# A change to a kernel

A Trainium2 kernel in Tile for eight cores. Each change is traced through the code before it is run; then its result is given, and at the end why.

## The inputs

From the reference program:

~~~python
kernel_name = 'mk_xattn_ffn_d1_seqx_r4_02fcbf'
~~~

The reference program's inputs, by name, type and shape, before any split over the cores:

~~~text
x: bfloat16 [8, 256, 256]
ctx_1024: bfloat16 [8, 77, 256]
L0_xattn_wq: bfloat16 [256, 1024]
L0_xattn_wk: bfloat16 [256, 1024]
L0_xattn_wv: bfloat16 [256, 1024]
L0_xattn_wo: bfloat16 [1024, 256]
L0_xattn_bo: bfloat16 [256]
L0_xattn_w1: bfloat16 [256, 1024]
L0_xattn_b1: bfloat16 [1024]
L0_xattn_w2: bfloat16 [1024, 256]
L0_xattn_b2: bfloat16 [256]
L0_xattn_ln1_g: bfloat16 [256]
L0_xattn_ln1_b: bfloat16 [256]
L0_xattn_ln2_g: bfloat16 [256]
L0_xattn_ln2_b: bfloat16 [256]
L0_ffn_router_weight: bfloat16 [16, 256]
L0_ffn_e_bias: bfloat16 [16]
L0_ffn_gate_w: bfloat16 [16, 128, 256]
L0_ffn_up_w: bfloat16 [16, 128, 256]
L0_ffn_down_w: bfloat16 [16, 256, 128]
L0_ffn_sh_gate_w: bfloat16 [256, 256]
L0_ffn_sh_up_w: bfloat16 [256, 256]
L0_ffn_sh_down_w: bfloat16 [256, 256]
~~~

## The kernel

This version passes the check below.

~~~python
from concourse import mybir
from concourse.libnrt import (
    PhysicalAddress,
    get_dma_mask_from_physical,
    logical_to_physical_core_id,
)
BF = mybir.dt.bfloat16
F32 = mybir.dt.float32
ACT = mybir.ActivationFunctionType
ALU = mybir.AluOpType
AX = mybir.AxisListType
EPS = 1e-5
NK = 77
def input_shard_spec():
    return {
        "x": (("core_a", "core_b", "hbm"), None, None),
        "ctx_1024": (("core_a", "core_b", "hbm"), None, None),
    }
def kernel(tc, ins, outs):
    nc = tc.nc
    out = outs[0]
    full = lambda v: v[tuple(slice(None) for _ in v.shape)]
    x, ctx = full(ins["x"]), full(ins["ctx_1024"])
    W = {k[len("L0_xattn_"):]: full(v) for k, v in ins.items() if k.startswith("L0_xattn_")}
    Fw = {k[len("L0_ffn_"):]: full(v) for k, v in ins.items() if k.startswith("L0_ffn_")}
    with tc.sbuf_pool(name="const", bufs=1) as cp, tc.sbuf_pool(name="work", bufs=1) as wp, \
            tc.sbuf_pool(name="rot", bufs=4) as rp, tc.psum_pool(name="ps", bufs=7) as pp, \
            tc.psum_pool(name="pw", bufs=1) as pw:
        T = range(2)
        v, s, g, pe = nc.vector, nc.scalar, nc.gpsimd, nc.tensor
        Eng = mybir.EngineType
        def ps(shape, dt=F32, name="ps"):
            return pp.tile(shape, dt, name=name, tag="ps")
        def wtile(shape, dt, name):
            return wp.tile(shape, dt, name=name)
        xt = wtile([128, 2, 256], BF, "xt")
        ct = wtile([NK, 256], BF, "ct")
        rows = [cp.tile([128, 128], BF, name=f"rows{i}") for i in T]
        wk, wq, wv, w1 = (wtile([128, 2, 1024], BF, n) for n in ("wk", "wq", "wv", "w1"))
        wo, w2 = (wtile([128, 8, 256], BF, n) for n in ("wo", "w2"))
        def row(eng, w, dst):
            eng.dma_start(out=dst, in_=w.rearrange("(a p) -> a p", p=128))
        def wload(eng, w, t):
            eng.dma_start(out=t[:], in_=w.rearrange("(a p) n -> p a n", p=128))
        brow = cp.tile([128, 512], BF, name="brow")
        for r in rows:
            v.memset(r[:], 0.0)
        v.memset(brow[:, 0:256], 0.0)
        s.dma_start(out=ct[:], in_=ctx[0])
        nc.sync.dma_start(out=xt[:], in_=x[0].rearrange("(p t) d -> p t d", t=2))
        row(s, W["ln1_b"], rows[0][2:4])
        row(nc.sync, W["ln1_g"], rows[0][0:2])
        s.dma_start(out=brow[0:1, 0:256], in_=W["bo"].unsqueeze(0))
        for w, t in (("wk", wk), ("wq", wq), ("wv", wv), ("wo", wo), ("w1", w1), ("w2", w2)):
            wload(nc.sync, W[w], t)
        b1r = cp.tile([128, 128], BF, name="b1r")
        v.memset(brow[:, 256:512], 0.0)
        v.memset(b1r[:], 0.0)
        eb = wtile([128, 16], BF, "eb")
        row(nc.sync, W["ln2_g"], rows[1][0:2])
        row(nc.sync, W["ln2_b"], rows[1][2:4])
        row(nc.sync, W["b1"], b1r[0:8])
        nc.sync.dma_start(out=brow[0:1, 256:512], in_=W["b2"].unsqueeze(0))
        nc.sync.dma_start(out=eb[:], in_=Fw["e_bias"].unsqueeze(0).to_broadcast([128, 16]))
        gT = wtile([128, 2, 18 * 128], BF, "gT")
        uT = wtile([128, 2, 18 * 128], BF, "uT")
        dT = wtile([128, 18 * 256], BF, "dT")
        rwT = wtile([128, 2, 16], BF, "rwT")
        gw = Fw["gate_w"].rearrange("e i h -> (e i) h")
        uw = Fw["up_w"].rearrange("e i h -> (e i) h")
        nc.sync.dma_start_transpose(out=rwT[:], in_=Fw["router_weight"])
        nc.sync.dma_start_transpose(out=gT[:, :, 2048:], in_=Fw["sh_gate_w"])
        nc.sync.dma_start_transpose(out=uT[:, :, 2048:], in_=Fw["sh_up_w"])
        for h in range(2):
            c = slice(h * 1024, (h + 1) * 1024)
            nc.sync.dma_start_transpose(out=gT[:, :, c], in_=gw[c])
            nc.sync.dma_start_transpose(out=uT[:, :, c], in_=uw[c])
        nc.sync.dma_start_transpose(out=dT[:, 4096:].rearrange("p (a b) -> p a b", a=2), in_=Fw["sh_down_w"])
        nc.sync.dma_start_transpose(out=dT[:, 0:4096].unsqueeze(1), in_=Fw["down_w"].rearrange("e h i -> (e h) i"))
        sched = tc.manual_schedule(engines={Eng.PE, Eng.Activation, Eng.Pool, Eng.DVE})
        sched.__enter__()
        ones = cp.tile([128, 128], BF, name="ones")
        v.memset(ones[:], 1.0)
        ident = cp.tile([128, 128], BF, name="ident")
        g.memset(ident[:], 0.0)
        g.affine_select(out=ident[:], in_=ident[:], compare_op=ALU.not_equal, fill=1.0, base=0,
                        pattern=[[-1, 128]], channel_multiplier=1)
        vf1 = cp.tile([128, 4], F32, name="vf1")
        vf2 = cp.tile([128, 4], F32, name="vf2")
        identf = cp.tile([128, 128], F32, name="identf")
        g.tensor_copy(identf[:], ident[:])
        epst = cp.tile([128, 2], F32, name="epst")
        v.memset(epst[:, 0:1], EPS)
        v.memset(epst[:, 1:2], EPS * EPS)
        mt = cp.tile([128, 8, 128], BF, name="mt")
        v.memset(mt[:], 0.0)
        rn = cp.tile([128, 2, 16], BF, name="rn")
        sel = cp.tile([128, 8, 16], BF, name="sel")
        v.memset(sel[:], 0.0)
        self_ = sel[:].rearrange("p a b -> p (a b)")
        v.memset(self_[0:64, 0:127:18], 1.0)
        v.memset(self_[64:128, 1:128:18], 1.0)
        tie = cp.tile([128, 16], F32, name="tie")
        warm = pw.tile([128, 256], F32, name="warm", tag="w")
        def fill(n):
            for _ in range(n):
                pe.matmul(warm[:, 0:128], ones[:], ones[:], start=True, stop=True)
        def stats(mv, src, npart):
            st = rp.tile([128, 6], F32, name="st")
            v.bn_stats(st[0:npart], src)
            return lambda: v.bn_aggr(mv, st[0:npart])
        def transposed(src, npart, pool=pp, tag="ps"):
            pt = pool.tile([128, 2, 128], BF, name="pt", tag=tag)
            for kt in range(2):
                pe.transpose(pt[:, kt, 0:npart], src[0:npart, kt * 128:(kt + 1) * 128], ident[0:npart, 0:npart])
            return pt
        def columns(dst, r):
            p = ps([128, 128], BF)
            pe.transpose(p[:], r[:], ident[:])
            v.tensor_copy(dst[:], p[:, 0:4])
        def affine(dst, pt, vf, n):
            for kt in range(2):
                v.tensor_scalar(dst[:, kt, :], pt[:, kt, 0:n], vf[:, kt:kt + 1], vf[:, 2 + kt:3 + kt],
                                op0=ALU.mult, op1=ALU.add)
        def affine_s(dst, pt, vf, n):
            for kt in range(2):
                s.activation(dst[:, kt, :], pt[:, kt, 0:n], ACT.Identity, scale=vf[:, kt:kt + 1],
                             bias=vf[:, 2 + kt:3 + kt])
        mvc = wtile([128, 2], F32, "mvc")
        mvx = wtile([128, 2, 2], F32, "mvx")
        sdc, rc = wtile([128, 1], F32, "sdc"), wtile([128, 1], F32, "rc")
        sdx, rx = wtile([128, 2, 2], F32, "sdx"), wtile([128, 2, 2], F32, "rx")
        fill(25)
        a0 = stats(mvx[:, 0, :], xt[:, 0, :], 128)
        ac = stats(mvc[0:NK], ct[:], NK)
        ac()
        s.activation(sdc[0:NK], mvc[0:NK, 1:2], ACT.Sqrt, bias=epst[0:NK, 0:1])
        a1 = stats(mvx[:, 1, :], xt[:, 1, :], 128)
        a0()
        a1()
        s.activation(sdx[:, 1, :], mvx[:, :, 1], ACT.Sqrt, bias=epst[:, 1:2], scale=1.0 + EPS)
        s.activation(sdx[:, 0, :], mvx[:, :, 1], ACT.Sqrt, bias=epst[:, 0:1])
        kz = wtile([128, 256], BF, "kz")
        v.reciprocal(rc[0:NK], sdc[0:NK])
        v.tensor_scalar(kz[0:NK], ct[:], mvc[0:NK, 0:1], rc[0:NK], op0=ALU.subtract, op1=ALU.mult)
        columns(vf1, rows[0])
        fill(7)
        knT = wtile([128, 2, NK], BF, "knT")
        pk = transposed(kz, NK)
        v.reciprocal(rx[:], sdx[:])
        qnT = wtile([128, 2, 256], BF, "qnT")
        affine_s(knT[:], pk, vf1, NK)
        fill(3)
        pq, xq = {}, {}
        for t in T:
            qz = wtile([128, 256], BF, f"qz{t}")
            v.tensor_scalar(qz[:], xt[:, t, :], mvx[:, t, 0:1], rx[:, 1, t:t + 1], op0=ALU.subtract, op1=ALU.mult)
            pq[t] = transposed(qz, 128)
            fill(4)
        for t in T:
            affine(qnT[:, :, t * 128:(t + 1) * 128], pq[t], vf1, 128)
            xq[t] = wtile([128, 256], F32, f"xq{t}")
            g.tensor_scalar(xq[t][:], xt[:, t, :], mvx[:, t, 0:1], rx[:, 0, t:t + 1], op0=ALU.subtract, op1=ALU.mult)
        def proj(w, h):
            p = ps([128, 512])
            for kt in range(2):
                pe.matmul(p[0:NK, :], knT[:, kt, :], w[:, kt, h * 512:(h + 1) * 512], start=kt == 0, stop=kt == 1)
            return p
        heads = lambda ap: ap.rearrange("p (h d) -> p h d", d=64)
        kss, kr = wtile([128, 16], F32, "kss"), wtile([128, 16], F32, "kr")
        kn, vsb = wtile([128, 16, 64], BF, "kn"), wtile([128, 1024], BF, "vsb")
        ksq = wtile([128, 8, NK], BF, "ksq")
        for h in T:
            p = ps([128, 4, NK])
            for j in range(4):
                m = 4 * h + j
                for kt in range(2):
                    pe.matmul(p[:, j, :], wk[:, kt, m * 128:(m + 1) * 128], knT[:, kt, :], start=kt == 0, stop=kt == 1)
            s.activation(ksq[:, 4 * h:4 * h + 4], p[:], ACT.Square)
        qsb, qsq, qn = (wtile([128, 8, 256], BF, n) for n in ("qsb", "qsq", "qn"))
        def qproj(i):
            p = ps([128, 2, 256])
            for j in range(2):
                m = i * 2 + j
                for kt in range(2):
                    pe.matmul(p[:, j, :], wq[:, kt, m * 128:(m + 1) * 128], qnT[:, kt, :], start=kt == 0, stop=kt == 1)
            s.copy(qsb[:, 2 * i:2 * i + 2], p[:])
        def qsquare(eng, i):
            c = slice(2 * i, 2 * i + 2)
            eng.tensor_mul(qsq[:, c], qsb[:, c], qsb[:, c])
        def kscale(h):
            v.tensor_tensor(kn[0:NK, h * 8:h * 8 + 8], heads(pk[h][0:NK]),
                            kr[0:NK, h * 8:h * 8 + 8].unsqueeze(2).to_broadcast([NK, 8, 64]), op=ALU.mult)
        def vproj(h):
            p = proj(wv, h)
            s.copy(vsb[0:NK, h * 512:(h + 1) * 512], p[0:NK])
        res = {}
        def residual(t):
            res[t] = ps([128, 256], name=f"res{t}")
            pe.matmul(res[t][:], identf[:], xq[t][:], start=True, stop=False)
            pe.matmul(res[t][:], ones[:], brow[:, 0:256], start=False, stop=False)
        pk = {h: proj(wk, h) for h in T}
        kp = ps([128, 16])
        for m in range(8):
            pe.matmul(kp[0:NK, :], ksq[:, m, :], sel[:, m, :], start=m == 0, stop=m == 7)
        v.tensor_scalar_max(kss[0:NK], kp[0:NK], 1e-24)
        v.reciprocal(kss[0:NK], kss[0:NK])
        qproj(0)
        qsquare(g, 0)
        s.activation(kr[0:NK], kss[0:NK], ACT.Sqrt)
        kscale(0)
        qproj(1)
        qsquare(g, 1)
        kscale(1)
        qproj(2)
        qsquare(v, 2)
        qproj(3)
        qsquare(v, 3)
        vproj(0)
        residual(0)
        vproj(1)
        residual(1)
        sp, rnb, qss = {}, {}, wtile([128, 2, 16], F32, "qss")
        for t in T:
            sp[t] = ps([128, 16])
            for m in range(8):
                pe.matmul(sp[t][:], qsq[:, m, t * 128:(t + 1) * 128], sel[:, m, :], start=m == 0, stop=m == 7)
            v.tensor_scalar_max(qss[:, t], sp[t][:], 1e-24)
            v.reciprocal(qss[:, t], qss[:, t])
            s.activation(rn[:, t, :], qss[:, t], ACT.Sqrt)
            rnb[t] = wtile([128, 16, 64], BF, f"rnb{t}")
            v.tensor_copy(rnb[t][:], rn[:, t, :].unsqueeze(2).to_broadcast([128, 16, 64]))
        knf = kn[:].rearrange("p h d -> p (h d)")
        def mtile(i):
            mp = ps([128, 4, 128])
            for j in range(4):
                c = slice((i * 4 + j) * 128, (i * 4 + j + 1) * 128)
                pe.matmul(mp[:, j, :], vsb[0:NK, c], knf[0:NK, c], start=True, stop=True)
            copy = (v.tensor_copy, s.copy)[i]
            copy(mt[0:64, i * 4:i * 4 + 4, 0:64], mp[0:64, :, 0:64])
            copy(mt[64:128, i * 4:i * 4 + 4, 64:128], mp[64:128, :, 64:128])
        mtile(0)
        mtile(1)
        wf = wtile([128, 8, 256], BF, "wf")
        def wfold(i):
            fp = ps([128, 2, 256])
            for j in range(2):
                pe.matmul(fp[:, j, :], mt[:, i * 2 + j, :], wo[:, i * 2 + j, :], start=True, stop=True)
            s.copy(wf[:, 2 * i:2 * i + 2, :], fp[:])
        def qscale(t, i):
            p = ps([128, 4, 128], BF)
            for j in range(4):
                m = i * 4 + j
                pe.transpose(p[:, j, :], rnb[t][:, 2 * m:2 * m + 2, :].rearrange("p a b -> p (a b)"), ident[:])
            c = (slice(None), slice(4 * i, 4 * i + 4), slice(t * 128, (t + 1) * 128))
            v.tensor_mul(qn[c], p[:], qsb[c])
        def attn(t):
            for m in range(8):
                pe.matmul(res[t][:], qn[:, m, t * 128:(t + 1) * 128], wf[:, m, :], start=False, stop=m == 7)
        nhalf = cp.tile([128, 1], F32, name="nhalf")
        g.memset(nhalf[:], -0.5)
        every = [[wtile([128, 4, 256], BF, f"every{t}{i}") for i in range(2)] for t in T]
        for e in every[0] + every[1]:
            g.memset(e[:], 0.0)
        for i in range(16):
            g.memset(tie[:, i:i + 1], -i * 1e-30)
        def ln_stats(src):
            mv = rp.tile([128, 2], F32, name="mv")
            stats(mv[:], src, 128)()
            ri = rp.tile([128, 1], F32, name="ri")
            v.tensor_scalar_add(ri[:], mv[:, 1:2], EPS)
            g.tensor_tensor(ri[:], ri[:], nhalf[:], op=ALU.pow)
            return mv, ri
        def ln_apply(src, name, mv, ri, *where):
            z = wtile([128, 256], BF, name)
            v.tensor_scalar(z[:], src[:], mv[:, 0:1], ri[:], op0=ALU.subtract, op1=ALU.mult)
            return transposed(z, 128, *where)
        def mlp_bias(t):
            pg = []
            for i in range(2):
                p = ps([128, 4, 128])
                pe.matmul(p[:], b1r[:], ident[:, 4 * i:4 * i + 4].unsqueeze(2).to_broadcast([128, 4, 128]),
                          start=True, stop=False)
                pg.append(p)
            return pg
        def mlp_norm(t, pt):
            xnT = wtile([128, 2, 128], BF, f"xnT{t}")
            affine(xnT[:], pt, vf2, 128)
            return xnT
        def mlp_in(t, i):
            p = pg[t][i]
            for j in range(4):
                m = i * 4 + j
                for kt in range(2):
                    pe.matmul(p[:, j, :], w1[:, kt, m * 128:(m + 1) * 128], xnT[t][:, kt, :],
                              start=False, stop=j == 3 and kt == 1)
            s.activation(hT[t][:, 4 * i:4 * i + 4], p[:], ACT.Gelu)
        xr, x1 = {}, {}
        def mlp_skip(t):
            xr[t] = wtile([128, 256], F32, f"xr{t}")
            s.copy(xr[t][:], res[t][:])
            g.tensor_add(xr[t][:], xr[t][:], xt[:, t, :])
        po = {}
        def mlp_out(t, hT):
            po[t] = ps([128, 256])
            pe.matmul(po[t][:], ones[:], brow[:, 256:512], start=True, stop=False)
            for m in range(8):
                pe.matmul(po[t][:], hT[:, m, :], w2[:, m, :], start=False, stop=m == 7)
        def mlp_add(t):
            x1[t] = wtile([128, 256], F32, f"x1{t}")
            v.tensor_add(x1[t][:], po[t][:], xr[t][:])
        def moe_hidden(t, pt):
            hd = wtile([128, 2, 128], BF, f"hd{t}")
            v.tensor_copy(hd[:], pt[:])
            return hd
        def logits(t):
            for kt in range(2):
                pe.matmul(lp[:, t, :], hd[t][:, kt, :], rwT[:, kt, :], start=kt == 0, stop=kt == 1)
        def route(t):
            f = lambda shape, n: wtile(shape, F32, f"{n}{t}")
            sg, sc, key, wr = (f([128, 16], n) for n in ("sg", "sc", "key", "wr"))
            su, mx = f([128, 4, 2], "su"), f([128, 4, 2], "mx")
            g1, g2, cmp = f([128, 4], "g1"), f([128, 4], "g2"), f([128, 4, 4], "cmp")
            top, ws = f([128, 8], "top"), f([128, 1], "ws")
            cw = wtile([128, 16], BF, f"cw{t}")
            s.activation(sg[:], lp[:, t, :], ACT.Tanh, scale=0.5)
            v.tensor_scalar(sg[:], sg[:], 0.5, 0.5, op0=ALU.mult, op1=ALU.add)
            v.tensor_add(sc[:], sg[:], eb[:])
            s4 = sc[:].rearrange("p (g a b) -> p g a b", a=2, b=2)
            v.tensor_tensor(su[:], s4[:, :, :, 0], s4[:, :, :, 1], op=ALU.add)
            v.tensor_tensor(mx[:], s4[:, :, :, 0], s4[:, :, :, 1], op=ALU.max)
            v.tensor_tensor(g2[:], su[:, :, 0], su[:, :, 1], op=ALU.max)
            v.tensor_tensor(g1[:], mx[:, :, 0], mx[:, :, 1], op=ALU.add)
            v.tensor_tensor(g1[:], g1[:], g2[:], op=ALU.max)
            v.tensor_tensor(cmp[:], g1[:].unsqueeze(1).to_broadcast([128, 4, 4]),
                            g1[:].unsqueeze(2).to_broadcast([128, 4, 4]), op=ALU.is_gt)
            v.tensor_reduce(g2[:], cmp[:], axis=AX.X, op=ALU.add)
            v.scalar_tensor_tensor(key[:].rearrange("p (g a) -> p g a", a=4),
                                   g2[:].unsqueeze(2).to_broadcast([128, 4, 4]), 1.5,
                                   sc[:].rearrange("p (g a) -> p g a", a=4), op0=ALU.is_lt, op1=ALU.mult)
            v.tensor_add(key[:], key[:], tie[:])
            v.max(top[:], key[:])
            v.scalar_tensor_tensor(wr[:], key[:], top[:, 3:4], sg[:], op0=ALU.is_ge, op1=ALU.mult, accum_out=ws[:])
            v.tensor_scalar(ws[:], ws[:], 1e-20, None, op0=ALU.add)
            v.reciprocal(ws[:], ws[:])
            v.tensor_scalar(cw[:], wr[:], ws[:], 2.5, op0=ALU.mult, op1=ALU.mult)
            return cw
        hu = [wtile([128, 18, 128], BF, f"hu{t}") for t in T]
        hw = [wtile([128, 16, 128], BF, f"hw{t}") for t in T]
        yo = [wtile([128, 256], BF, f"yo{t}") for t in T]
        def moe_in(t, qd, pool=False):
            es = [16, 17] if qd == 4 else range(qd * 4, qd * 4 + 4)
            n = len(es)
            gp, up = ps([128, 4, 128]), ps([128, 4, 128])
            for p, wt in ((gp, gT), (up, uT)):
                for j, e in enumerate(es):
                    for kt in range(2):
                        pe.matmul(p[:, j, :], wt[:, kt, e * 128:(e + 1) * 128], hd[t][:, kt, :],
                                  start=kt == 0, stop=kt == 1)
            sl = rp.tile([128, 4, 128], BF, name="sl", bufs=6)
            s.activation(sl[:, 0:n], gp[:, 0:n], ACT.Silu)
            dst = hu[t][:, es[0]:es[0] + n]
            if pool:
                us = rp.tile([128, 4, 128], BF, name="us")
                s.copy(us[:, 0:n], up[:, 0:n])
                g.tensor_mul(dst, us[:, 0:n], sl[:, 0:n])
            else:
                v.tensor_mul(dst, up[:, 0:n], sl[:, 0:n])
        def moe_w(t, qd):
            bp = ps([128, 4, 128], BF)
            for j in range(4):
                e = qd * 4 + j
                pe.transpose(bp[:, j, :], cw[t][:, e:e + 1].to_broadcast([128, 128]), ident[:])
            c = slice(4 * qd, 4 * qd + 4)
            v.tensor_mul(hw[t][:, c], hu[t][:, c], bp[:])
        def moe_out(t, es):
            res[t] = ps([128, 256], name=f"y{t}")
            for e in es:
                src = hu if e >= 16 else hw
                pe.matmul(res[t][:], src[t][:, e, :], dT[:, e * 256:(e + 1) * 256], start=e == 16, stop=e == 15)
        wfold(0)
        wfold(1)
        qscale(0, 0)
        qscale(0, 1)
        wfold(2)
        qscale(1, 0)
        wfold(3)
        dummy = wtile([128, 2], F32, "dummy")
        s.activation(dummy[:, 0:1], epst[:, 0:1], ACT.Gelu)
        st, pt, hd, xnT, pg = {}, {}, {}, {}, {}
        hT = [wtile([128, 8, 128], BF, f"hT{t}") for t in T]
        attn(0)
        qscale(1, 1)
        columns(vf2, rows[1])
        st[0] = ln_stats(res[0][:])
        pg[0] = mlp_bias(0)
        attn(1)
        pg[1] = mlp_bias(1)
        fill(6)
        pt[0] = ln_apply(res[0], "z20", *st[0])
        st[1] = ln_stats(res[1][:])
        mlp_skip(0)
        mlp_skip(1)
        xnT[0] = mlp_norm(0, pt[0])
        mlp_in(0, 0)
        pt[1] = ln_apply(res[1], "z21", *st[1], pw, "w")
        xnT[1] = mlp_norm(1, pt[1])
        mlp_in(0, 1)
        mlp_in(1, 0)
        mlp_out(0, hT[0])
        mlp_add(0)
        st[0] = ln_stats(x1[0][:])
        mlp_in(1, 1)
        s.activation(dummy[:, 1:2], epst[:, 0:1], ACT.Silu)
        mlp_out(1, hT[1])
        pt[0] = ln_apply(x1[0], "z30", *st[0])
        mlp_add(1)
        hd[0] = moe_hidden(0, pt[0])
        sched.__exit__(None, None, None)
        sched = tc.manual_schedule(engines={Eng.PE, Eng.Activation, Eng.Pool})
        sched.__enter__()
        st[1] = ln_stats(x1[1][:])
        lp = pw.tile([128, 2, 16], F32, name="lp", tag="w")
        logits(0)
        cw = [route(0)]
        moe_in(0, 4)
        pt[1] = ln_apply(x1[1], "z31", *st[1])
        moe_in(0, 0)
        hd[1] = moe_hidden(1, pt[1])
        logits(1)
        cw.append(route(1))
        moe_in(0, 1)
        moe_in(0, 2)
        moe_in(0, 3)
        ov = out.rearrange("b (p t) d -> t p b d", t=2)
        coll = tc.collective(replica_groups=[list(range(8))], shared_outs=[e[:] for e in every[0] + every[1]], sems=4)
        cc = coll.__enter__()
        def gather(t):
            near, far = cc.sems[2 * t], cc.sems[2 * t + 1]
            parts = ((near, slice(0, 4)), (far, slice(4, 8)))
            for arm in tc.SwitchCoreId([Eng.Pool], n=128):
                rank = arm.logical % 8
                phys = [logical_to_physical_core_id(arm.logical - rank + r, arm.node_id_4, trn_type="TRN2")
                        for r in range(8)]
                masks = [get_dma_mask_from_physical(p, phys[0]) for p in phys]
                root = PhysicalAddress.from_phys(phys[0])
                cc.remote_dma(every[t][rank // 4][:, rank % 4, :], yo[t][:], remote_sem=(near, far)[rank // 4],
                              pid=root.pnc, routing_id=root.rid, dma_engine_mask=masks[rank])
                if rank == 0:
                    for i, (sem, r) in enumerate(parts):
                        cc.wait_inc(sem, sum(m.bit_count() for m in masks[r]), acquire=[every[t][i][:]])
            for i, (sem, r) in enumerate(parts):
                nc.sync.dma_start(out=ov[t][:, r], in_=every[t][i][:])
        bs1 = wtile([128, 16, 128], BF, "bs1")
        cwd = nc.dram_tensor("cw_rows", [16, 128], BF)
        moe_in(1, 4)
        cwp = ps([16, 128], BF)
        pe.transpose(cwp[:], cw[1][:], ident[:])
        cwT = wtile([16, 128], BF, "cwT")
        v.tensor_copy(cwT[:], cwp[:])
        nc.sync.dma_start(out=full(cwd), in_=cwT[:])
        nc.sync.dma_start(out=bs1[:], in_=full(cwd).unsqueeze(0).to_broadcast([128, 16, 128]))
        for qd in range(4):
            moe_w(0, qd)
        moe_in(1, 0)
        moe_out(0, [16, 17] + list(range(16)))
        v.tensor_add(yo[0][:], res[0][:], x1[0][:])
        gather(0)
        moe_in(1, 1)
        moe_in(1, 2)
        moe_in(1, 3)
        for qd in range(4):
            e = slice(4 * qd, 4 * qd + 4)
            v.tensor_mul(hw[1][:, e], hu[1][:, e], bs1[:, e])
        moe_out(1, [16, 17] + list(range(16)))
        v.tensor_add(yo[1][:], res[1][:], x1[1][:])
        gather(1)
        coll.__exit__(None, None, None)
        sched.__exit__(None, None, None)
~~~

## The check

Each version is built for the chip and then run in the instruction-level simulator with its race detector on. The run must end, and the outputs must be finite and agree with the reference within bounds. A version can fail by a data race, a semaphore race, a deadlock, NaN or inf, wrong values, a read of memory that it has not written, or a refusal by the build. The simulator fills memory that was never written with NaN and refuses most reads of bytes that still belong to an earlier tile. Tile gives a tile its slot at its first write; tiles of one tag take their slots in the order in which the code first writes them, while other ready work may be reordered; a deadlock over slots is found when the kernel is built.

## Change 1, to the kernel above

~~~diff
--- before.py
+++ after.py
@@ -87,8 +87,6 @@
                         pattern=[[-1, 128]], channel_multiplier=1)
         vf1 = cp.tile([128, 4], F32, name="vf1")
         vf2 = cp.tile([128, 4], F32, name="vf2")
-        identf = cp.tile([128, 128], F32, name="identf")
-        g.tensor_copy(identf[:], ident[:])
         epst = cp.tile([128, 2], F32, name="epst")
         v.memset(epst[:, 0:1], EPS)
         v.memset(epst[:, 1:2], EPS * EPS)
@@ -100,7 +98,14 @@
         self_ = sel[:].rearrange("p a b -> p (a b)")
         v.memset(self_[0:64, 0:127:18], 1.0)
         v.memset(self_[64:128, 1:128:18], 1.0)
+        nhalf = cp.tile([128, 1], F32, name="nhalf")
+        g.memset(nhalf[:], -0.5)
+        every = [[wtile([128, 4, 256], BF, f"every{t}{i}") for i in range(2)] for t in T]
+        for e in every[0] + every[1]:
+            g.memset(e[:], 0.0)
         tie = cp.tile([128, 16], F32, name="tie")
+        for i in range(16):
+            g.memset(tie[:, i:i + 1], -i * 1e-30)
         warm = pw.tile([128, 256], F32, name="warm", tag="w")
         def fill(n):
             for _ in range(n):
@@ -159,7 +164,7 @@
             fill(4)
         for t in T:
             affine(qnT[:, :, t * 128:(t + 1) * 128], pq[t], vf1, 128)
-            xq[t] = wtile([128, 256], F32, f"xq{t}")
+            xq[t] = wtile([128, 256], BF, f"xq{t}")
             g.tensor_scalar(xq[t][:], xt[:, t, :], mvx[:, t, 0:1], rx[:, 0, t:t + 1], op0=ALU.subtract, op1=ALU.mult)
         def proj(w, h):
             p = ps([128, 512])
@@ -197,29 +202,37 @@
         res = {}
         def residual(t):
             res[t] = ps([128, 256], name=f"res{t}")
-            pe.matmul(res[t][:], identf[:], xq[t][:], start=True, stop=False)
+            pe.matmul(res[t][:], ident[:], xq[t][:], start=True, stop=False)
             pe.matmul(res[t][:], ones[:], brow[:, 0:256], start=False, stop=False)
-        pk = {h: proj(wk, h) for h in T}
+        knf = kn[:].rearrange("p h d -> p (h d)")
+        def mtile(i, copy):
+            mp = ps([128, 4, 128])
+            for j in range(4):
+                c = slice((i * 4 + j) * 128, (i * 4 + j + 1) * 128)
+                pe.matmul(mp[:, j, :], vsb[0:NK, c], knf[0:NK, c], start=True, stop=True)
+            copy(mt[0:64, i * 4:i * 4 + 4, 0:64], mp[0:64, :, 0:64])
+            copy(mt[64:128, i * 4:i * 4 + 4, 64:128], mp[64:128, :, 64:128])
+        pk = {0: proj(wk, 0)}
+        qproj(0)
         kp = ps([128, 16])
         for m in range(8):
             pe.matmul(kp[0:NK, :], ksq[:, m, :], sel[:, m, :], start=m == 0, stop=m == 7)
         v.tensor_scalar_max(kss[0:NK], kp[0:NK], 1e-24)
         v.reciprocal(kss[0:NK], kss[0:NK])
-        qproj(0)
-        qsquare(g, 0)
+        qproj(1)
+        qsquare(v, 0)
         s.activation(kr[0:NK], kss[0:NK], ACT.Sqrt)
+        qsquare(g, 1)
+        pk[1] = proj(wk, 1)
         kscale(0)
-        qproj(1)
-        qsquare(g, 1)
-        kscale(1)
         qproj(2)
         qsquare(v, 2)
         qproj(3)
         qsquare(v, 3)
         vproj(0)
-        residual(0)
         vproj(1)
-        residual(1)
+        kscale(1)
+        mtile(0, s.copy)
         sp, rnb, qss = {}, {}, wtile([128, 2, 16], F32, "qss")
         for t in T:
             sp[t] = ps([128, 16])
@@ -229,18 +242,14 @@
             v.reciprocal(qss[:, t], qss[:, t])
             s.activation(rn[:, t, :], qss[:, t], ACT.Sqrt)
             rnb[t] = wtile([128, 16, 64], BF, f"rnb{t}")
-            v.tensor_copy(rnb[t][:], rn[:, t, :].unsqueeze(2).to_broadcast([128, 16, 64]))
-        knf = kn[:].rearrange("p h d -> p (h d)")
-        def mtile(i):
-            mp = ps([128, 4, 128])
-            for j in range(4):
-                c = slice((i * 4 + j) * 128, (i * 4 + j + 1) * 128)
-                pe.matmul(mp[:, j, :], vsb[0:NK, c], knf[0:NK, c], start=True, stop=True)
-            copy = (v.tensor_copy, s.copy)[i]
-            copy(mt[0:64, i * 4:i * 4 + 4, 0:64], mp[0:64, :, 0:64])
-            copy(mt[64:128, i * 4:i * 4 + 4, 64:128], mp[64:128, :, 64:128])
-        mtile(0)
-        mtile(1)
+        def rspread(eng, t, h):
+            eng.tensor_copy(rnb[t][:, h], rn[:, t, h].unsqueeze(2).to_broadcast([128, h.stop - h.start, 64]))
+        rspread(v, 0, slice(0, 8))
+        rspread(v, 0, slice(8, 16))
+        rspread(g, 1, slice(0, 16))
+        mtile(1, v.tensor_copy)
+        residual(0)
+        residual(1)
         wf = wtile([128, 8, 256], BF, "wf")
         def wfold(i):
             fp = ps([128, 2, 256])
@@ -257,19 +266,14 @@
         def attn(t):
             for m in range(8):
                 pe.matmul(res[t][:], qn[:, m, t * 128:(t + 1) * 128], wf[:, m, :], start=False, stop=m == 7)
-        nhalf = cp.tile([128, 1], F32, name="nhalf")
-        g.memset(nhalf[:], -0.5)
-        every = [[wtile([128, 4, 256], BF, f"every{t}{i}") for i in range(2)] for t in T]
-        for e in every[0] + every[1]:
-            g.memset(e[:], 0.0)
-        for i in range(16):
-            g.memset(tie[:, i:i + 1], -i * 1e-30)
-        def ln_stats(src):
+        def ln_stats(src, pool):
             mv = rp.tile([128, 2], F32, name="mv")
             stats(mv[:], src, 128)()
             ri = rp.tile([128, 1], F32, name="ri")
-            v.tensor_scalar_add(ri[:], mv[:, 1:2], EPS)
-            g.tensor_tensor(ri[:], ri[:], nhalf[:], op=ALU.pow)
+            if pool:
+                g.tensor_scalar(ri[:], mv[:, 1:2], EPS, -0.5, op0=ALU.add, op1=ALU.pow)
+            else:
+                s.activation(ri[:], mv[:, 1:2], ACT.Sqrt, bias=epst[:, 0:1])
             return mv, ri
         def ln_apply(src, name, mv, ri, *where):
             z = wtile([128, 256], BF, name)
@@ -295,20 +299,20 @@
                     pe.matmul(p[:, j, :], w1[:, kt, m * 128:(m + 1) * 128], xnT[t][:, kt, :],
                               start=False, stop=j == 3 and kt == 1)
             s.activation(hT[t][:, 4 * i:4 * i + 4], p[:], ACT.Gelu)
-        xr, x1 = {}, {}
+        rb, x1, po = {}, {}, {}
         def mlp_skip(t):
-            xr[t] = wtile([128, 256], F32, f"xr{t}")
-            s.copy(xr[t][:], res[t][:])
-            g.tensor_add(xr[t][:], xr[t][:], xt[:, t, :])
-        po = {}
-        def mlp_out(t, hT):
+            rb[t] = wtile([128, 256], BF, f"rb{t}")
+            s.copy(rb[t][:], res[t][:])
+        def mlp_out(t):
             po[t] = ps([128, 256])
-            pe.matmul(po[t][:], ones[:], brow[:, 256:512], start=True, stop=False)
+            pe.matmul(po[t][:], ident[:], xt[:, t, :], start=True, stop=False)
+            pe.matmul(po[t][:], ident[:], rb[t][:], start=False, stop=False)
+            pe.matmul(po[t][:], ones[:], brow[:, 256:512], start=False, stop=False)
             for m in range(8):
-                pe.matmul(po[t][:], hT[:, m, :], w2[:, m, :], start=False, stop=m == 7)
-        def mlp_add(t):
+                pe.matmul(po[t][:], hT[t][:, m, :], w2[:, m, :], start=False, stop=m == 7)
+        def mlp_keep(t):
             x1[t] = wtile([128, 256], F32, f"x1{t}")
-            v.tensor_add(x1[t][:], po[t][:], xr[t][:])
+            s.copy(x1[t][:], po[t][:])
         def moe_hidden(t, pt):
             hd = wtile([128, 2, 128], BF, f"hd{t}")
             v.tensor_copy(hd[:], pt[:])
@@ -383,48 +387,50 @@
         qscale(0, 0)
         qscale(0, 1)
         wfold(2)
+        wfold(3)
         qscale(1, 0)
-        wfold(3)
+        qscale(1, 1)
         dummy = wtile([128, 2], F32, "dummy")
-        s.activation(dummy[:, 0:1], epst[:, 0:1], ACT.Gelu)
         st, pt, hd, xnT, pg = {}, {}, {}, {}, {}
         hT = [wtile([128, 8, 128], BF, f"hT{t}") for t in T]
         attn(0)
-        qscale(1, 1)
         columns(vf2, rows[1])
-        st[0] = ln_stats(res[0][:])
+        attn(1)
+        st[0] = ln_stats(res[0][:], False)
         pg[0] = mlp_bias(0)
-        attn(1)
         pg[1] = mlp_bias(1)
         fill(6)
+        v.reciprocal(st[0][1][:], st[0][1][:])
         pt[0] = ln_apply(res[0], "z20", *st[0])
-        st[1] = ln_stats(res[1][:])
+        st[1] = ln_stats(res[1][:], False)
+        s.activation(dummy[:, 0:1], epst[:, 0:1], ACT.Gelu)
         mlp_skip(0)
-        mlp_skip(1)
         xnT[0] = mlp_norm(0, pt[0])
         mlp_in(0, 0)
+        v.reciprocal(st[1][1][:], st[1][1][:])
         pt[1] = ln_apply(res[1], "z21", *st[1], pw, "w")
         xnT[1] = mlp_norm(1, pt[1])
         mlp_in(0, 1)
+        mlp_skip(1)
         mlp_in(1, 0)
-        mlp_out(0, hT[0])
-        mlp_add(0)
-        st[0] = ln_stats(x1[0][:])
+        mlp_out(0)
         mlp_in(1, 1)
         s.activation(dummy[:, 1:2], epst[:, 0:1], ACT.Silu)
-        mlp_out(1, hT[1])
-        pt[0] = ln_apply(x1[0], "z30", *st[0])
-        mlp_add(1)
+        st[0] = ln_stats(po[0][:], True)
+        mlp_keep(0)
+        mlp_out(1)
+        pt[0] = ln_apply(po[0], "z30", *st[0])
         hd[0] = moe_hidden(0, pt[0])
+        st[1] = ln_stats(po[1][:], True)
+        mlp_keep(1)
         sched.__exit__(None, None, None)
         sched = tc.manual_schedule(engines={Eng.PE, Eng.Activation, Eng.Pool})
         sched.__enter__()
-        st[1] = ln_stats(x1[1][:])
         lp = pw.tile([128, 2, 16], F32, name="lp", tag="w")
         logits(0)
         cw = [route(0)]
         moe_in(0, 4)
-        pt[1] = ln_apply(x1[1], "z31", *st[1])
+        pt[1] = ln_apply(po[1], "z31", *st[1])
         moe_in(0, 0)
         hd[1] = moe_hidden(1, pt[1])
         logits(1)
~~~

### Trace

1. The diff in order.
 - `identf` and its Pool copy go.
 - `nhalf`, `every` and `tie` memsets move up, before `warm`.
 - `xq` becomes BF; `residual` multiplies with `ident`.
 - `knf` and `mtile(i, copy)` move up. `pk` is filled in two steps; `qproj`, `qsquare`, `kscale` and `vproj` are reordered; the residuals move after `mtile(1, ...)`.
 - `rspread` replaces the `rnb` copy.
 - `ln_stats` gains `pool`: a Pool `tensor_scalar` with pow, or an ACT Sqrt with a later `v.reciprocal`.
 - `xr` becomes `rb` (BF). `mlp_out` adds `xt` and `rb` on PE; `mlp_keep` copies `po` to `x1`.
 - The MLP calls are reordered; `po` feeds the last LN. Tags touched: "ps" (7 slots), "w" (1 slot), and "st", "mv", "ri" (4 each).

2. Removed names. Does anything still read `identf`, `xr` or `mlp_add`? `identf` had one reader, now `pe.matmul(res[t][:], ident[:], xq[t][:], ...)`. `xr` was read only in `mlp_skip` and `mlp_add`, both replaced. `nhalf` is still written but has no reader, which is harmless. The `cwp` transpose uses `ident`. Every `ln_stats` call now has two arguments, and both `mlp_out` calls have one.

3. Moved memsets. `tie` is created directly before its loop, and the `every` tiles before theirs. The readers (`route`, the collective) come far later. `wp` and `cp` have bufs=1 with distinct names, so no slot is shared. SBUF use falls: `identf` gives back 512 B, the two `xq` 1 KiB, and `xr` to `rb` another 1 KiB per partition.

4. Residual operands. `ident` and `xq` are both bf16, written by Pool before the read. The first matmul has `start=True` over [128,256] and the bias matmul has `start=False`. `attn` then adds eight, with `stop` at m=7. The Trainium skill on PSUM says a `first_mm` clears the whole bank's bits; does another group open in that bank? Each "ps" tile pads to one bank, so `res[0]` and `res[1]` stand alone and nothing clears them between `residual` and `attn`.

5. K path. `pk` first names the transposed `kz`, read by `affine_s` and done with. It is then rebound to `{0: proj(wk, 0)}`, and `pk[1]` is added before `kscale(1)`. `kscale(0)` reads `kr`, whose Sqrt is written above it; `kss` comes from `kp` after `ksq`. So both keys exist before use and the values have writers.

6. `mtile(0, s.copy)` reads columns 0 to 511 of `vsb` and `knf`: `vproj(0)` and `kscale(0)` wrote them. `mtile(1, v.tensor_copy)` reads 512 to 1023: `vproj(1)` and `kscale(1)` are earlier. The diagonal blocks of `mt` are written over the early `v.memset(mt[:], 0.0)`. `wfold` follows both.

7. `rspread`. For t=0 the halves 0:8 and 8:16 cover all 16 heads; for t=1 Pool writes 0:16. The source slice [128,8] or [128,16] is unsqueezed and broadcast to 64, matching `rnb[t][:, h]`. All operands are in SBUF, which Pool can access. `rn[:, t, :]` is written by ACT in the loop above. `qscale(0, 0)` comes later. The order across engines is a tracked tile dependence.

8. PSUM slots through the K and Q part. Can an eighth tile be asked for while seven are live in program order? `pk[0]` 1; `qproj(0)` 2, then back to 1; `kp` 2, then 1; `qproj(1)` 2, then 1; `pk[1]` 2; `kscale(0)` leaves 1. `qproj(2)`, `qproj(3)` and the two `vproj` each peak at 2. `kscale(1)` leaves 0. `mtile`, `sp[0]`, `sp[1]` are transient. Then the two residual tiles stay: 2. The wfold and qscale tiles peak at 3.

9. Slots through the MLP. After `attn(1)` and the transient `columns` tile: `res` 2. `pg[0]` makes 4, `pg[1]` 6, and `pt[0]` makes exactly 7. `mlp_norm(0)` frees `pt[0]`. `mlp_in(0,0)` frees a `pg`. `res[0]` ends at `mlp_skip(0)`. `pt[1]` takes the "w" slot, whose `warm` tile has its last use in `fill(6)`, earlier in the code. `mlp_in(0,1)`, `mlp_skip(1)` and `mlp_in(1,0)` leave only `pg[1][1]`; `po[0]` then makes 2. `po[1]` and `pt[0]` bring it to 3 at most. No request exceeds seven.

10. Longer life of `po`. `po[1]` now lives into the second schedule until `ln_apply(po[1], "z31", ...)`. Between stand `lp` (tag "w", after `pt[1]` was read by `mlp_norm(1)`) and the two tiles of `moe_in(0, 4)`, so 3 live. `pt[1]` makes 2 to 4. DVE is unscheduled here, but its reads of `po[1]` depend on nothing held behind them.

11. Bank conflict: `bn_stats` on DVE and `s.copy` in `mlp_keep` both read `po[t]`. The Trainium skill's PSUM page warns that even two readers in one bank raise a collision. Neither has a hand-written wait, but Tile serializes two engines on one bank of a tensor. The same holds for `mlp_skip` against `ln_apply(res[t])`. These accesses are ordered.

12. LN values, first kind: ACT writes sqrt(var+EPS) with the `epst` bias, `v.reciprocal(st[0][1][:], ...)` inverts it, and `ln_apply` multiplies. For t=1 the reciprocal also precedes `z21`. Each inversion occurs once. Second kind: Pool computes (var+EPS)^-0.5 from `mv`, in SBUF, with no reciprocal. The passing code already used pow on Pool through `tensor_tensor`; whether the `tensor_scalar` form accepts it the Trainium skill does not say, and no printed line refuses it. Variance is nonnegative and EPS is positive, so no NaN arises. "mv" and "ri" each get four tiles for four slots.

13. `mlp_out`. The sum is `xt` (start), `rb`, the b2 row through `ones`, then eight `w2` products with stop at m=7. That equals the former `po + xr`. `rb[0]` is written by `mlp_skip(0)`, `rb[1]` by `mlp_skip(1)`, both before their `mlp_out`. `x1[t]`, read for `yo`, is the `s.copy` of the same sum.

14. Accuracy. `xq` and `rb` are rounded to bf16, about 2^-9 relative each. `qn`, `wf`, `hT` and `hd` are bf16 already, so the added error is of the same order. Could an expert choice flip? A near tie could, but `hd` before the router already carries such rounding. The bound itself is not printed.

15. ACT order: all Sqrt calls precede the Gelu dummy, then Gelu, then the Silu dummy; results do not depend on it. `dummy` has two separate columns, each written only.

16. Forecast: no slot cycle, missing writer or wrong formula is found. The riskiest new access is `po[t]` read by ACT and DVE and held longer, closed by Tile's bank ordering and the count of at most 4 live tiles. What remains is rounding near routing ties and the Pool pow form. A pass is expected.

Verdict before the run: it passes the check (chance of passing: 83 in 100).

### Result

The version was refused by the build.

~~~text
AssertionError: tensor_scalar on nc.gpsimd: op0=add and op1=pow must each be one of bypass, add, subtract, mult, max, min, is_equal, is_gt, is_ge, is_le, is_lt, the Pool engine's TENSOR_SCALAR op set (neuron-cc: NCC_IXCG966 "Instruction engine check failed (Pool)"; a bit-vector op pair is a Vector-engine-only form there, NCC_IBIR766). not_equal and the bit-vector ops run on nc.vector.tensor_scalar; divide, pow, mod and abs_max on neither engine's tensor_scalar
~~~

## Trying a fix

Step 12 of the trace named this line as the open point. The message refuses `op0=add and op1=pow` of `tensor_scalar` on `nc.gpsimd`: in `ln_stats`, the `pool` branch issues `g.tensor_scalar(..., EPS, -0.5, op0=ALU.add, op1=ALU.pow)`, and `pow` is outside the listed set.

~~~diff
--- before.py
+++ after.py
@@ -272,5 +272,6 @@
             ri = rp.tile([128, 1], F32, name="ri")
             if pool:
-                g.tensor_scalar(ri[:], mv[:, 1:2], EPS, -0.5, op0=ALU.add, op1=ALU.pow)
+                g.tensor_scalar(ri[:], mv[:, 1:2], EPS, None, op0=ALU.add)
+                g.tensor_tensor(ri[:], ri[:], nhalf[:], op=ALU.pow)
             else:
                 s.activation(ri[:], mv[:, 1:2], ACT.Sqrt, bias=epst[:, 0:1])
~~~

The add is in the printed set, and `tensor_tensor` with `ALU.pow` and `nhalf` on Pool was in the passing version. Both Pool instructions work on the same 128 partitions, so each core reads what it wrote itself. No tile or slot is added, and `nhalf` is written early. Remaining risks are a second refusal that the first one hid and bf16 rounding of `xq` and `rb` near routing ties; both look modest. Chance of passing: 83 in 100.

The patched version passed the check.

The run confirms that splitting the fused instruction lets the version build and keeps the outputs within bounds; the patched version was not run on a chip. The patch cures the fault. Both operations stay on Pool, so what it gives up is the single fused instruction; the rest of the change remains. The other printed Pool `tensor_scalar`, for `xq`, uses `subtract` and `mult` and needs no mending.

## Why change 1 failed

The deciding rule comes from the build: the set of legal ops belongs to an instruction form on an engine, so an op accepted in one form may be refused in another. Moving the fused line to Vector would not help, since that engine's form refuses the power too. Before the change, Vector's `tensor_scalar_add` did the sum and a Pool `tensor_tensor` with `nhalf` took the power.

On a chip. The build refuses this version, so no program exists and nothing reaches a chip.

The trace in hindsight. Step 12 went wrong. It reached the right line and raised the right question, whether "the `tensor_scalar` form accepts it", then moved on with "no printed line refuses it". That took legality from the absence of a rule, and treated an op accepted in `tensor_tensor` as a hint for `tensor_scalar`.

The earlier code held a warning. It kept a [128,1] tile `nhalf` filled with -0.5 and spent a separate Pool `tensor_tensor` on the power, although a two-op `tensor_scalar` with immediates would be shorter. Step 2 even noted that `nhalf` no longer had a reader; that is harmless in itself, but the unread tile was what the abandoned two-instruction form left behind.

Step 16 named the Pool pow form as a remaining risk but ranked the `po` accesses above it. The conclusions of the slot and value steps agree with the patched version passing.

To carry over. When a change moves an op to another instruction form or another engine, as here from a Pool `tensor_tensor` with `pow` into a Pool `tensor_scalar`, check each op against the op set of that form on that engine. A constant tile left without a reader, such as `nhalf`, shows that the older two-instruction form may have been needed.
